# A change to a kernel

A Trainium2 kernel in raw Bass. Each change is traced through the code before it is run; then its result is given, and at the end why.

## The inputs

From the reference program:

~~~python
kernel_name = 'mk_adaln_d1_jaxref_r8_39fba8'
_drawn_inputs = setup_inputs
def setup_inputs(seed: int=0):
    np.random.seed(seed)
    _w = jnp.asarray
    def _L0_attn_setup():
        import jax, jax.numpy as jnp
        import numpy as np
        N_HEADS = 16
        def _alibi_causal_mask(T, n_heads, dtype):
            slopes = (1.0 / jnp.power(2.0, jnp.arange(1, n_heads + 1, dtype=dtype)))[:, None, None]
            idx = jnp.arange(T)
            rel = (idx[None, :] - idx[:, None]).astype(dtype)
            alibi = jnp.tril(rel)
            causal = jnp.where(idx[None, :] > idx[:, None], -jnp.inf, 0.0).astype(dtype)
            return (alibi + causal)[None, :, :] * slopes
        key = jax.random.key(seed)
        ks = jax.random.split(key, 5)
        B, T, C = (2, 256, 128)
        scale = 0.02
        return {'x': jax.random.normal(ks[0], (B, T, C), dtype=jnp.float32), 'W_attn': jax.random.normal(ks[1], (C, 3 * C), dtype=jnp.float32) * scale, 'b_attn': jax.random.normal(ks[2], (3 * C,), dtype=jnp.float32) * scale, 'W_proj': jax.random.normal(ks[3], (C, C), dtype=jnp.float32) * scale, 'b_proj': jax.random.normal(ks[4], (C,), dtype=jnp.float32) * scale}
    _L0_attn_in = _L0_attn_setup()
    def _L0_ffn_setup():
        import jax, jax.numpy as jnp
        import numpy as np
        B, S, D, F_DIM, E, TOPK = (2, 128, 128, 512, 8, 2)
        key = jax.random.key(seed)
        k0, k1, k2, k3 = jax.random.split(key, 4)
        hidden_states = jax.random.normal(k0, (B, S, D), dtype=jnp.float32)
        router_w = jax.random.normal(k1, (E, D), dtype=jnp.float32) * 0.02
        w1 = jax.random.normal(k2, (E, F_DIM, D), dtype=jnp.float32) * 0.02
        w2 = jax.random.normal(k3, (E, D, F_DIM), dtype=jnp.float32) * 0.02
        expert_scale = jnp.ones((E,), dtype=jnp.float32)
        return {'hidden_states': hidden_states, 'router_w': router_w, 'w1': w1, 'w2': w2, 'expert_scale': expert_scale}
    _L0_ffn_in = _L0_ffn_setup()
    _L0_c = _w((lambda *s: np.random.randn(*s).astype(np.float32) * 0.05)(1, 128))
    _L0_wmod = _w((lambda *s: np.random.randn(*s).astype(np.float32) * 0.05)(128, 6 * 128) * 128 ** (-0.5))
    _d = {'L0_attn_x': _L0_attn_in['x'], 'L0_attn_W_attn': _L0_attn_in['W_attn'], 'L0_attn_b_attn': _L0_attn_in['b_attn'], 'L0_attn_W_proj': _L0_attn_in['W_proj'], 'L0_attn_b_proj': _L0_attn_in['b_proj'], 'L0_ffn_router_w': _L0_ffn_in['router_w'], 'L0_ffn_w1': _L0_ffn_in['w1'], 'L0_ffn_w2': _L0_ffn_in['w2'], 'L0_ffn_expert_scale': _L0_ffn_in['expert_scale'], 'L0_c': _L0_c, 'L0_wmod': _L0_wmod}
    _x0 = _d['L0_attn_x']
    _d['L0_attn_x'] = jax.random.normal(jax.random.fold_in(jax.random.key(seed), 1), (1, 2048, 128), dtype=_x0.dtype)
    del _x0
    return _d
def setup_inputs(seed=0):
    import zlib
    import numpy as np
    out = dict(_drawn_inputs(seed))
    spreads = {'L0_ffn_expert_scale': (1.0, 0.6)}
    factors = {'L0_attn_W_attn': 8.0,
     'L0_attn_b_attn': 8.0,
     'L0_attn_W_proj': 8.0,
     'L0_attn_b_proj': 8.0,
     'L0_ffn_router_w': 7.208,
     'L0_ffn_w1': 6.346,
     'L0_ffn_w2': 6.311,
     'L0_c': 5.332,
     'L0_wmod': 5.65}
    for name, (base, spread) in spreads.items():
        noise = np.random.default_rng([zlib.crc32(name.encode()), seed]).standard_normal(out[name].shape)
        drawn = base * np.exp(spread * noise) if base else spread * noise
        out[name] = jnp.asarray(drawn.astype(out[name].dtype))
    for name, factor in factors.items():
        out[name] = (out[name] * factor).astype(out[name].dtype)
    return out
~~~

## The kernel

This version passes the check below. Parts that the changes do not touch are left out, as marked.

~~~python
from contextlib import ExitStack
import numpy as np
import concourse.bass as bass
from concourse import mybir
T, C, H, D = 2048, 128, 16, 8
P = 128
NT = T // P
CW = 512
NC_ = T // CW
TPC = CW // P
HG = 4
G = H // HG
# ... lines 13 to 16 left out
PAIRS = HG // 2
HALF = P // 2
PRODUCTS = 6
ALIBI0 = PRODUCTS * D
MAX0 = ALIBI0 + 4
ROWS1, ROWS2 = MAX0, MAX0 + 3
# ... lines 23 to 34 stand in the diff
    return CW - P * max(0, sb - TPC * j)
def value_parts(j, kbs):
    parts, at_ = [], 0
    for kb in kbs:
# ... lines 39 to 43 left out
    for piece in (parts[:len(parts) // 2], parts[len(parts) // 2:]):
        joined = []
        for kb, a, c0, c1 in piece:
            if joined and joined[-1][0] == kb:
                joined[-1] = (kb, joined[-1][1], joined[-1][2], c1)
            else:
                joined.append((kb, a, c0, c1))
# ... lines 51 to 83 stand in the diff
def turns(p, first, last):
    found = []
    for u in range(2 * NC_ if not last else NC_):
        end = TSTART[u % NC_ + 1] + NTASK * (u // NC_)
# ... lines 88 to 91 left out
        else:
            steps = [q for q in range(NSTEP) if PLAN[first][q][-1] >= end + SETTLE]
            if not steps:
                continue
            at = steps[0]
# ... lines 97 to 111 stand in the diff
    e.sem_inc(s, -n)
class Own:
    def __init__(self, e, s):
        self.e, self.s, self.n = e, s, 0
    def inc(self, ins):
        self.n += 1
        ins.then_inc(self.s, 1)
        return self.n
    def wait(self, n=None):
        self.e.wait_ge(self.s, self.n if n is None else n)
    def reset(self):
        self.wait()
        self.e.sem_inc(self.s, -self.n)
        self.n = 0
def build(nc, a):
    fp32, bf16, fp32r = mybir.dt.float32, mybir.dt.bfloat16, mybir.dt.float32r
    ALU, ACT, AX = mybir.AluOpType, mybir.ActivationFunctionType, mybir.AxisListType
    ds = bass.ds
    with ExitStack() as ctx:
        def sb(name, shape, dt=fp32):
            return ctx.enter_context(nc.sbuf_tensor(name, shape, dt))
# ... lines 133 to 135 left out
        def sem(name):
            return ctx.enter_context(nc.semaphore(name))
        x_sb = sb("x_sb", [P, NT, C])
        ident = sb("ident_sb", [P, P])
# ... lines 140 to 170 left out
        q32 = sb("q32", [P, 2, CW])
# ... lines 172 to 179 left out
        q_aug = under("q_aug", [P, 2, PAIRS, T], bf16)
        w2_hi = sb("w2_hi", [P, E * FC, C], fp32r)
        k_aug = under("k_aug", [P, 2, PAIRS, T], bf16)
        hs_hi = sb("hs_hi", [P, 2, FC, CW], fp32r)
# ... lines 184 to 190 stand in the diff
        maskQ = sb("maskQ", [P, 2, P], bf16)
# ... lines 192 to 198 stand in the diff
        rl = sb("rl", [P, 2, CW // 32])
        yn = sb("yn", [P, G * T])
        lmax = sb("lmax", [P, NT])
# ... lines 202 to 213 left out
        b1 = ctx.enter_context(nc.psum_tensor("b1", [P, RING1, CW], fp32))
        b2 = ctx.enter_context(nc.psum_tensor("b2", [P, RING2, CW], fp32))
        pv = ctx.enter_context(nc.psum_tensor("pv", [P, CW], fp32))
# ... lines 217 to 219 left out
        x_in = [sem(f"x_in{c}") for c in range(NC_)]
        c_in, wmod_in, w_in, mask_in, late_in = sem("c_in"), sem("wmod_in"), sem("w_in"), sem("mask_in"), sem("late_in")
        res_s, piece2_s = sem("res_s"), sem("piece2_s")
        modc_s, bqk_s, gate_ps = sem("modc_s"), sem("bqk_s"), sem("gate_ps")
        dve_s, act_s, pool_s = sem("dve_self"), sem("act_self"), sem("pool_self")
        dve_g, pool_g = sem("dve_group"), sem("pool_group")
        rB_s, rT_s = sem("rB_s"), sem("rT_s")
        silu_c, silbc_s, mod_ps, gate_s = sem("silu_c"), sem("silbc_s"), sem("mod_ps"), sem("gate_s")
        var_s, rstd_s, xn_s, xT_ps, hT_s = sem("var_s"), sem("rstd_s"), sem("xn_s"), sem("xT_ps"), sem("hT_s")
        qk_ps, v_ps, q32_s, v_s, piece_s = sem("qk_ps"), sem("v_ps"), sem("q32_s"), sem("v_s"), sem("piece_s")
        piece_out = [sem(f"piece_out{c}") for c in range(NC_)]
        aug0_in = [sem(f"aug0_in{c}") for c in range(NC_)]
        aug_in, aug_free, const_in = sem("aug_in"), sem("aug_free"), [sem("const_in0"), sem("const_in1")]
        s1_ready, s1_free = sem("s1_ready"), sem("s1_free")
# ... lines 234 to 240 stand in the diff
        pj_ps, x2_s = sem("pj_ps"), sem("x2_s")
        lraw_s = sem("lraw_s")
        w2_dve, lo_s, back_s, acc_s = sem("w2_dve"), sem("lo_s"), sem("back_s"), sem("acc_s")
        ct_ps, ct_s, ct_out, cb_used, comb_s = sem("ct_ps"), sem("ct_s"), sem("ct_out"), sem("cb_used"), sem("comb_s")
        cb_in = [sem(f"cb_in{e}") for e in range(E)]
        hhi_s = sem("hhi_s")
        w1_s, hlo_s = sem("w1_s"), sem("hlo_s")
        lg_ps, lg_s, pe_s, d_s, ed_s = sem("lg_ps"), sem("lg_s"), sem("pe_s"), sem("d_s"), sem("ed_s")
        up_ready, hs_ready, y_ready, y_free = (sem(n) for n in ("up_ready", "hs_ready", "y_ready", "y_free"))
        out_s, stored = sem("out_s"), sem("stored")
# ... lines 251 to 253 left out
        def load_stack(e, g, buf, c0, c1, done):
            t0, t1 = c0 * CW, c1 * CW
            for half in range(2):
                rows_ = slice(HALF * half, HALF * half + ALIBI0)
                for aug, dram in ((q_aug, q_dram), (k_aug, k_dram)):
                    src = dram.rearrange("(g b s d) p t -> g s (d p) b t", b=PAIRS, s=2, d=D)
                    e.dma_start(aug[rows_, buf, :, t0:t1], src[g, half, :, :, t0:t1]).then_inc(done, 16)
        def load_alibi(e, g, buf, done):
            for half in range(2):
                rows_ = slice(HALF * half + ALIBI0, HALF * half + MAX0)
                for k, aug in enumerate((q_aug, k_aug)):
                    src = a["alibi"][k].rearrange("r (g b s) t -> g s r b t", b=PAIRS, s=2)
# ... lines 266 to 276 stand in the diff
            loads[1:1] = [(ident[:, :], a["ident"], w_in), (wqkv[:, :], a["wqkv"], w_in), (bqk[:, :], a["bqk"], w_in),
                          (bv_bc[:, :], a["bv"].to_broadcast([P, C]), w_in)]
            for half in range(2):
# ... lines 280 to 283 left out
            for dst, src, done in loads:
                sp.dma_start(dst, src).then_inc(done, 16)
            def constant_rows(k):
                load_alibi(sp, k, k, const_in[k])
                for half in range(2):
                    sp.dma_start(k_aug[HALF * half + MAX0:HALF * half + ROWS2, k, :, :], a["ones3"][:, 0:PAIRS, :]).then_inc(const_in[k], 16)
# ... lines 290 to 304 left out
            def group(g, first, last):
                for p in range(-1, NSTEP):
                    if p == (START[1] if first else 0) and not last:
                        take(sp, aug_free, 1)
                        load_stack(sp, g + 1, (g + 1) % 2, 0, NC_, aug_in)
                        if not first:
                            load_alibi(sp, g + 1, (g + 1) % 2, aug_in)
                    for u in turns(p, first, last):
                        if first and u == 0:
                            continue
                        take(sp, rows_s, 1)
                        send_rows(sp, u, (g + u // NC_) % 2)
# ... lines 317 to 350 left out
        def _(pe):
            mm = nc.tensor.matmul
# ... lines 353 to 368 left out
            for c in range(NC_):
                pe.wait_ge(hT_s, c + 1)
                for n in range(2):
                    if c:
                        pe.wait_ge(q32_s, 2 * (c - 1) + n + 1)
                    mm(b1[:, n, :], wqkv[:, n * C:(n + 1) * C], hT[:, c * CW:(c + 1) * CW], start=True, stop=True).then_inc(qk_ps, 1)
# ... lines 375 to 382 left out
                if c == 0:
                    pe.wait_ge(silbc_s, 1)
                    pe.wait_ge(modc_s, 1)
                    for n, m in enumerate((2, 5)):
                        last = mm(b1[:, 3, n * C:(n + 1) * C], silbc[:, :], wmod[:, m * C:(m + 1) * C], start=True, stop=True)
                    last.then_inc(gate_ps, 1)
# ... lines 389 to 400 stand in the diff
                t = (TPC * c + i) * P
                for g in range(G):
                    last = mm(banks(c)[0][:, i * C:(i + 1) * C], yn[:, g * T + t:g * T + t + P], wproj[:, g, :], start=(g == 0), stop=(g == G - 1))
# ... lines 404 to 419 left out
            def turn_weights(k):
                pe.wait_ge(comb_s, k + 1)
                out = b1[:, 3, :] if k == 0 else pv[:, :]
                nc.tensor.transpose(out[0:2 * TPC * E, 0:P], comb[:, 2 * TPC * k:2 * TPC * (k + 1), :], ident[:, :]).then_inc(ct_ps, 1)
            def group(g, first, last):
# ... lines 425 to 428 left out
                def mask_out(pair, at_, table, cols):
                    for h, (c0, c1) in enumerate(cols):
                        for half in range(2):
                            k = slice(HALF * half, HALF * half + HALF)
                            ins = mm(pair[half][:, at_ + c0:at_ + c1], identh[k, h, :], table[k, h, c0:c1], start=False, stop=True, skip_group_check=True)
                    return ins
# ... lines 435 to 441 stand in the diff
                        if first and k == 0:
                            pe.wait_ge(const_in[0], 6 * 16)
                        if k == NTASK:
                            take(pe, aug_in, (4 if first else 8) * 16)
                            if first:
# ... lines 447 to 460 stand in the diff
                    take(pe, nmp_s, 1)
                    slot = len(freed) % RING2
                    wait_slot(0)
# ... lines 464 to 474 left out
                def value_part(kb, hh, at_, c0, c1, step_):
                    j = STEPS[step_][0]
                    return mm(pv[32 * hh:32 * hh + 32, c0:c1], v_cur[:, kb, hh, :], probs[:, step_ % 2, hh, at_:at_ + c1 - c0],
                              start=(kb == 0 and c0 == 0), stop=(step_ + 1 == START[j + 1]), skip_group_check=True)
                def value_products(p, b):
# ... lines 480 to 487 stand in the diff
                        for hh in range(HG):
                            ins = value_part(kb, hh, at_, c0, c1, p - 1)
                            if b == 0 and n == 0 and hh == 0 and (p - 1 == 0 or (p - 1 - START[3] in (4, 8, 12))):
                                ins.then_inc(v_used, 1)
                    if b == PAIRS - 1:
                        ins.then_inc(pv_done, 1)
                def scores(p, b):
                    j, kbs = STEPS[p]
                    for half in range(2):
                        wait_slot(half)
                    pair = [b2[:, (len(freed) + half) % RING2, :] for half in range(2)]
                    at_ = 0
# ... lines 500 to 510 left out
                    for half in range(2):
                        n_exp[0] += 1
                        freed.append((exp_done, n_exp[0]))
                def step(p):
                    if p == 0:
# ... lines 516 to 530 stand in the diff
                                    pe.wait_ge(s1_free, n_task[0] + SLOTS)
                                for half in range(2):
                                    project(PROJECT[p], 2 * b + half)
# ... lines 534 to 546 left out
                pe.sem_inc(s1_free, -n_task[0])
                pe.sem_inc(exp_done, -n_exp[0])
            pe.sem_inc(aug_free, 1)
            group(0, True, False)
            pe.sem_inc(aug_free, 1)
            group(1, False, False)
            pe.sem_inc(aug_free, 1)
# ... lines 554 to 566 left out
            def chunk(t0, number):
                def down(e):
                    pe.wait_ge(lo_s, RING1 + FC * (e + 1))
# ... lines 570 to 580 left out
                for e in range(E):
                    if number == 0 and e in LAST_WAY:
                        {"project": lambda c: [project(c, i) for i in range(TPC)], "turn": turn_late, "logits": logits}[LAST_WAY[e]](NC_ - 1)
# ... lines 584 to 589 stand in the diff
                        mm(b1[:, n % RING1, :], lo, h_hi[:, ds(t0, CW)], start=False, stop=True).then_inc(up_ready, 1)
                    if e:
                        down(e - 1)
                    elif number != 0:
                        turn_back()
# ... lines 595 to 601 stand in the diff
            turn_weights(1)
            with pe.Fori(2, NC_) as c:
                chunk(pe.snap(c * CW), None)
            turn_back()
        @block.vector
        def _(dve):
# ... lines 608 to 639 left out
            def gates():
# ... lines 641 to 649 left out
                nc.vector.scalar_tensor_tensor(gate[:, :, :], gsgn[:, :, :], -1.0, gabs[:, :, :], ALU.add, ALU.mult).then_inc(gate_s, 1)
            for c in range(NC_):
                for n in range(2):
                    dve.wait_ge(q32_s, 2 * c + n + 1)
                    nc.vector.tensor_tensor(res[:, n, :], q32[:, n, :], pieces[:, c % 2, n, 0, :], ALU.subtract).then_inc(res_s, 1)
                if c == NC_ - 1:
                    dve.sem_inc(s1_free, 1)
                    biased_values(c)
                for n in range(2):
                    dve.wait_ge(piece2_s, 2 * c + n + 1)
                    nc.vector.tensor_tensor(pieces[:, c % 2, n, 2, :], res[:, n, :], pieces[:, c % 2, n, 1, :], ALU.subtract).then_inc(piece_s, 1)
                if c < NC_ - 1:
                    biased_values(c)
                if c == 0:
# ... lines 664 to 706 stand in the diff
                            mine.wait()
                            nc.vector.tensor_reduce(nmax[:, j % 2, :, :].rearrange("p r h -> p (r h)"), part[:, j % 2, :, 0:j + 1], AX.X, ALU.max,
                                                    negate=True).then_inc(nmax_s, 1)
                dve.sem_inc(s1_ready, -n_task)
                mine.reset()
# ... lines 712 to 715 left out
            def residual(c):
# ... lines 717 to 723 left out
            def keep_logits(c):
# ... lines 725 to 731 left out
            def route(k, part):
                n0, NH = 2 * TPC * k, 2 * TPC
                n = slice(n0, n0 + NH)
                wide = [P, NH, E]
                if part == 0:
                    dve.wait_ge(lraw_s, 2 * (k + 1))
                    step(V.tensor_reduce(lmax[:, n], lraw[:, n, :], AX.X, ALU.max))
                    V.tensor_tensor(lg[:, n, :], lraw[:, n, :], lmax[:, n].unsqueeze(2).to_broadcast(wide), ALU.subtract).then_inc(lg_s, 1)
                if part == 1:
                    dve.wait_ge(pe_s, k + 1)
                    step(V.tensor_reduce(psm[:, n], pr[:, n, :], AX.X, ALU.add))
                    step(V.reciprocal(psm[:, n], psm[:, n]))
                    step(V.tensor_tensor(pr[:, n, :], pr[:, n, :], psm[:, n].unsqueeze(2).to_broadcast(wide), ALU.mult))
                    each = [P, NH, E, E]
                    mine_e = pr[:, n, :].unsqueeze(3).to_broadcast(each)
                    other_e = pr[:, n, :].unsqueeze(2).to_broadcast(each)
                    own.inc(V.tensor_tensor(gt[:, n, :, :], other_e, mine_e, ALU.is_gt))
                    step(V.tensor_tensor(eq[:, n, :, :], other_e, mine_e, ALU.is_equal))
                if part == 2:
                    each = [P, NH, E, E]
                    step(V.tensor_tensor(eq[:, n, :, :], eq[:, n, :, :], tri8[:, None, :, :].to_broadcast(each), ALU.mult))
                    step(V.tensor_tensor(gt[:, n, :, :], gt[:, n, :, :], eq[:, n, :, :], ALU.add))
                    step(V.tensor_reduce(rank[:, n, :], gt[:, n, :, :], AX.X, ALU.add))
                    for b in range(TOPK):
                        step(V.tensor_scalar(hot[:, b, n, :], rank[:, n, :], float(b), None, ALU.is_equal))
                        step(V.tensor_tensor(lg[:, n, :], hot[:, b, n, :], pr[:, n, :], ALU.mult))
                        step(V.tensor_reduce(ptop[:, b, n], lg[:, n, :], AX.X, ALU.add))
                    V.tensor_tensor(wtop[:, 0, n], ptop[:, 1, n], ptop[:, 0, n], ALU.subtract).then_inc(d_s, 1)
                if part == 3:
                    dve.wait_ge(ed_s, k + 1)
                    step(V.tensor_scalar(psm[:, n], wtop[:, 1, n], 1.0, None, ALU.add))
                    step(V.reciprocal(wtop[:, 0, n], psm[:, n]))
                    step(V.tensor_tensor(wtop[:, 1, n], wtop[:, 1, n], wtop[:, 0, n], ALU.mult))
                    for b in range(TOPK):
                        step(V.tensor_tensor(hot[:, b, n, :], hot[:, b, n, :], wtop[:, b, n].unsqueeze(2).to_broadcast(wide), ALU.mult))
                    step(V.tensor_tensor(comb[:, n, :], hot[:, 0, n, :], hot[:, 1, n, :], ALU.add))
                    V.tensor_tensor(comb[:, n, :], comb[:, n, :], scale_bc[:, None, :].to_broadcast(wide), ALU.mult).then_inc(comb_s, 1)
            def keep_weights(k):
                dve.wait_ge(ct_ps, k + 1)
                V.tensor_copy(combT[:, :], (b1[:, 3, :] if k == 0 else pv[:, :])[0:2 * TPC * E, 0:P]).then_inc(ct_s, 1)
# ... lines 772 to 775 left out
            group(False, True)
            def split_w2(e):
                n = slice(e * FC, (e + 1) * FC)
# ... lines 779 to 785 stand in the diff
            def finish(t0):
                take(dve, back_s, 1)
                o = tmp.rearrange("p (i c) -> p i c", c=C)
                mine.inc(V.tensor_tensor(o, b2[:, 2, :].rearrange("p (i c) -> p i c", c=C), gate[:, 1:2, :].to_broadcast([P, TPC, C]), ALU.mult))
                mine.wait()
                V.tensor_tensor(xf[:, ds(t0, CW)], xf[:, ds(t0, CW)], tmp, ALU.add).then_inc(out_s, 1)
                mine.inc(V.memset(tick[:, 2:3], 0.0))
                mine.wait()
            def chunk(t_last, number):
                def add(e):
                    take(dve, cb_in[e], 16)
                    dve.wait_ge(y_ready, e + 1)
                    V.tensor_tensor(acc[:, :] if e == 0 else tmp, b2[:, e % 2, :], combB[e], ALU.mult).then_inc(y_free, 1)
                    mine.inc(V.memset(tick[:, 0:1], 0.0))
                    mine.wait()
                    if e == 0:
                        V.memset(tick[:, 3:4], 0.0).then_inc(cb_used, 1)
                    else:
                        V.tensor_tensor(acc[:, :], acc[:, :], tmp, ALU.add).then_inc(cb_used, 1)
                        mine.inc(V.memset(tick[:, 1:2], 0.0))
                        mine.wait()
                for e in range(E):
                    for f in range(FC):
                        n = e * FC + f
                        dve.wait_ge(hs_ready, n + 1)
                        V.tensor_tensor(hs_lo[:, e % 2, f, :], probs[:, e % 2, f, :], hs_hi[:, e % 2, f, :].bitcast(fp32), ALU.subtract).then_inc(lo_s, 1)
                    if e:
                        add(e - 1)
                    elif number != 0:
# ... lines 815 to 821 stand in the diff
                        if e == 3:
                            keep_logits(NC_ - 1)
                            route(1, 0)
# ... lines 825 to 829 left out
                V.memset(tick[:, 4:5], 0.0).then_inc(acc_s, 1)
                dve.sem_inc(y_ready, -E)
                dve.sem_inc(hs_ready, -E * FC)
# ... lines 833 to 840 left out
        def _(act):
            for dst, src, done in ((ccol[:, :], a["ccol"], c_in), (wmod[:, :], a["wmod"], wmod_in)):
                act.dma_start(dst, src).then_inc(done, 16)
# ... lines 844 to 863 left out
            for c in range(NC_):
# ... lines 865 to 875 left out
                for n in range(2):
                    act.wait_ge(res_s, 2 * c + n + 1)
                    nc.scalar.activation(pieces[:, c % 2, n, 1, :], res[:, n, :], ACT.Copy).then_inc(piece2_s, 1)
                if c + 2 < NC_:
                    scale_tokens(c + 2)
            def route_exp(k, b):
                n = slice(2 * TPC * k, 2 * TPC * (k + 1))
                if b == 0:
                    act.wait_ge(lg_s, k + 1)
                    nc.scalar.activation(pr[:, n, :], lg[:, n, :], ACT.Exp).then_inc(pe_s, 1)
# ... lines 886 to 892 stand in the diff
                    copy = nc.scalar.activation(rows[:, u % 2, :], b2[0:3 * HG, (n2 - 1) % RING2, 0:CW // 2].bitcast(bf16), ACT.Copy)
                    if first and u == 0:
                        own.inc(copy)
                        own.wait()
                        send_rows(act, 0, 0)
                    else:
                        copy.then_inc(rows_s, 1)
                for u in turns(-1, first, last):
                    n2 += 1
                    turned(u, n2)
                for p in range(NSTEP + 1):
                    if p < NSTEP:
                        w = PASS2[p] // HG
                        if p >= 2:
                            act.wait_ge(pv_done, p - 1)
                        for hh in range(HG):
                            n2 += 1
                            act.wait_ge(s2_ready, n2)
                            nc.scalar.activation(probs[:, p % 2, hh, 0:w], b2[:, (n2 - 1) % RING2, 0:w], ACT.Exp).then_inc(exp_done, 1)
                        for u in turns(p, first, last):
                            n2 += 1
                            turned(u, n2)
                    if last and p in TURN:
# ... lines 916 to 932 stand in the diff
                    if number == 0 and f == 0 and LAST_WAY.get(e) == "turn":
                        features(NC_ - 1, 1)
# ... lines 935 to 940 left out
                act.sem_inc(up_ready, -E * FC)
# ... lines 942 to 946 left out
        def _(pool):
            own = Own(pool, pool_s)
            norms = [0]
            def deviation(c, setup=False):
                norms[0] += 1
                pool.wait_ge(var_s, norms[0])
                n = slice(TPC * c, TPC * (c + 1))
                own.inc(nc.gpsimd.tensor_scalar(rstd[:, n], mv[:, n, 1], EPS, None, ALU.add))
                own.wait()
                if setup:
                    own.inc(nc.gpsimd.tensor_tensor(rstd[:, n], rstd[:, n], neg_half[:, 0:TPC], ALU.pow))
                    own.wait()
                    own.inc(nc.gpsimd.tensor_tensor(nmr[:, n], rstd[:, n], mv[:, n, 0], ALU.mult))
                    own.wait()
                    nc.gpsimd.tensor_scalar(nmr[:, n], nmr[:, n], -1.0, None, ALU.mult).then_inc(rstd_s, 1)
                else:
                    nc.gpsimd.tensor_tensor(rstd[:, n], rstd[:, n], neg_half[:, 0:TPC], ALU.pow).then_inc(rstd_s, 1)
# ... lines 964 to 971 left out
            nc.gpsimd.tensor_copy(maskQ[:, :, :], diag32[:, 1, :, :]).then_inc(masks_s, 1)
# ... lines 973 to 979 left out
            nc.gpsimd.tensor_tensor(wproj[:, :, :], wproj[:, :, :], gate[:, 0:1, :].to_broadcast([P, G, C]), ALU.mult).then_inc(wp_s, 1)
# ... lines 981 to 986 left out
                values(q, 0)
            mine = Own(pool, pool_g)
# ... lines 989 to 1010 stand in the diff
                        cut_maxima(u)
# ... lines 1012 to 1025 stand in the diff
                            if not last:
                                values(q, g + 1)
                    if last and p in HIGH:
                        c = HIGH[p]
                        pool.wait_ge(hT_s, NC_ + c + 1)
                        t = slice(CW * c, CW * (c + 1))
                        nc.gpsimd.tensor_copy(h_hi[:, t], hT[:, t]).then_inc(hhi_s, 1)
                    if last and p in W1_AT:
                        e = W1_AT.index(p)
                        if e == 0:
                            pool.wait_ge(late_in, 5 * 16)
                        w = slice(e * F, (e + 1) * F)
                        own.inc(nc.gpsimd.tensor_copy(w1_hi[:, w], w1T[:, w]))
                        own.wait()
                        nc.gpsimd.tensor_tensor(w1_lo[:, w], w1T[:, w], w1_hi[:, w].bitcast(fp32), ALU.subtract).then_inc(w1_s, 1)
                mine.reset()
            group(0, True, False)
# ... lines 1043 to 1050 stand in the diff
                own.wait()
                nc.gpsimd.tensor_tensor(w2_lo[:, n, :], w2T[:, n, :], w2_hi[:, n, :].bitcast(fp32), ALU.subtract).then_inc(w2_pool, 1)
                if e == 3:
# ... lines 1054 to 1098 left out
~~~

## The check

Each version is built for the chip and then run in the instruction-level simulator with its race detector on. The run must end, and the outputs must be finite and agree with the reference within bounds. A version can fail by a data race, a semaphore race, a deadlock, NaN or inf, wrong values, a read of memory that it has not written, or a refusal by the build. The simulator fills memory that was never written with NaN and refuses most reads of bytes that still belong to an earlier tile. The race detector takes semaphore waits and drains, with what follows from them, as order. Queue order serves between TensorE's matmuls and transposes, except in the row-tile case below; on another engine it does not order a compute instruction's write after an earlier compute instruction's read, whatever the distance. It also counts as data races, when nothing orders them, two engines on one PSUM bank and 32-partition quadrant, reads included; two matmuls from different row tiles of one tiling mode into one bank and quadrant; and two Pool instructions in which different Q7 cores both read or both write the same 16 partitions, the cores being counted from each operand's start partition. A wait on an engine's compute instruction covers its earlier compute instructions. Most reads of SBUF or PSUM bytes last written under another tensor's name are refused, padding included.

## Change 1, to the kernel above

~~~diff
--- before.py
+++ after.py
@@ -23,12 +23,14 @@
 STEPS = [(j, kbs) for j in range(NC_) for kbs in [[kb] for kb in range(TPC * j)] + [[TPC * j], [TPC * j + 1, TPC * j + 3], [TPC * j + 2]]]
 NSTEP = len(STEPS)
 START = [[s[0] for s in STEPS].index(j) for j in range(NC_)] + [NSTEP]
-TASKS = [(j, c, r, b) for j in range(NC_) for c in range(j + 1) for r in range(TPC) for b in range(PAIRS)]
-TSTART = [TPC * PAIRS * j * (j + 1) // 2 for j in range(NC_ + 1)]
+def task_rows(j, c):
+    return [(r,) for r in range(TPC)] if c < j else [(0, 1), (2,), (3,)]
+TASKS = [(j, c, rs, b) for j in range(NC_) for c in range(j + 1) for rs in task_rows(j, c) for b in range(PAIRS)]
 NTASK = len(TASKS)
-LEAD = 44
-FIRST_LEAD = 7
+TSTART = [[t[0] for t in TASKS].index(j) for j in range(NC_)] + [NTASK]
 SETTLE = 4
+AHEAD = 4
+LEAD = NTASK - TSTART[NC_ - 1] + SETTLE + AHEAD
 RING1, RING2 = 4, 3
 SLOTS = 2
 def width(j, sb):
@@ -51,33 +53,21 @@
         halves.append(joined)
     return halves
 VALUE_PARTS = [value_parts(j, kbs) for j, kbs in STEPS]
-OVER = 80
 PASS2 = [HG * sum(width(j, kb) for kb in kbs) for j, kbs in STEPS]
-PASS2_END = [sum(PASS2[:p]) for p in range(NSTEP + 1)]
-def task_width(k):
-    j, c, r, _ = TASKS[k % NTASK]
-    return (r + 1) * P if c == j else CW
-def vector_work(k):
-    return sum(2 * task_width(i) + OVER for i in range(k))
 def plan(first):
     if first:
-        knots = [(PASS2_END[START[j]], vector_work(TSTART[j + 1] + SETTLE + (6 if j else FIRST_LEAD))) for j in range(NC_)]
-        knots.append((PASS2_END[NSTEP], vector_work(NTASK + LEAD)))
+        knots = [(PAIRS * START[j], TSTART[j + 1] + SETTLE + AHEAD) for j in range(NC_)] + [(PAIRS * NSTEP, NTASK + LEAD)]
     else:
-        knots = [(0, vector_work(LEAD)), (PASS2_END[NSTEP], vector_work(NTASK + LEAD))]
-    k, rows_ = 0 if first else LEAD, []
+        knots = [(0, LEAD), (PAIRS * NSTEP, NTASK + LEAD)]
+    rows_ = []
     for p in range(NSTEP):
         row = []
         for b in range(PAIRS):
-            x = PASS2_END[p] + b * PASS2[p] // PAIRS
+            x = PAIRS * p + b + 1
             for (x0, y0), (x1, y1) in zip(knots, knots[1:]):
                 if x0 <= x <= x1:
-                    want = y0 + (y1 - y0) * (x - x0) / (x1 - x0)
-            while k < NTASK + LEAD and vector_work(k + 1) <= want:
-                k += 1
-            if p == NSTEP - 1 and b == PAIRS - 1:
-                k = NTASK + LEAD
-            row.append(k)
+                    want = y0 + (y1 - y0) * (x - x0) // (x1 - x0)
+            row.append(want)
         rows_.append(row)
     return rows_
 PLAN = {first: plan(first) for first in (True, False)}
@@ -97,15 +87,19 @@
         if at == p:
             found.append(u)
     return found
-NORM_AT = ((2, 3), (START[1] + 2, 0), (START[2] + 3, 1), (START[3] + 2, 2))
-PROJECT = {19: 0, 21: 1, 27: 2}
-TURN = {22: 0, 24: 1, 31: 2}
-LOGITS = {24: 0, 25: 1, 32: 2}
-HIGH = {23: 0, 24: 1, 31: 2}
-ROUTE = {26: 0, 29: 1, 30: 2, 33: 3}
-ROUTE_EXP = {27: 0, 32: 1}
+COPY_AT = {START[1]: 0, START[2]: 1, START[3]: 2, NSTEP: 3}
+UNITS = [(g, j) for j in range(NC_) for g in range(G)]
+SUMS_AT = [17, 17, 18, 18, 19, 20, 20, 21, 22, 22, 23, 24, 29, 30, 32]
+NORM_AT = [p + 1 for p in SUMS_AT]
+PROJECT = {20: 0, 23: 1, 27: 2}
+RESIDUAL = {p + 1: c for p, c in PROJECT.items()}
+TURN = {23: 0, 26: 1, 30: 2}
+HIGH = {24: 0, 27: 1, 31: 2}
+LOGITS = {25: 0, 28: 1, 32: 2}
+ROUTE = {29: 0, 31: 1, 32: 2, 34: 3}
+ROUTE_EXP = {30: 0, 33: 1}
 W1_AT = [4, 6, 8, 10, 12, 14, 16, 18]
-WEIGHTS_AT = NSTEP - 1
+WEIGHTS_AT = NSTEP
 LAST_WAY = {2: "project", 3: "turn", 4: "logits"}
 def take(e, s, n):
     e.wait_ge(s, n)
@@ -184,7 +178,7 @@
         part = sb("part", [P, 2, TPC * HG, NC_])
         nmax = sb("nmax", [P, 2, TPC, HG])
         nres = sb("nres", [P, 2, TPC, HG])
-        nmp = sb("nmp", [P, 2, TPC, 3, HG], bf16)
+        nmp = sb("nmp", [P, 2, TPC, HG, 3], bf16)
         identb = sb("identb", [P, P], bf16)
         diag32 = early[:, 12 * C:16 * C].rearrange("p (a h k) -> p a h k", a=2, h=2)
         identh = sb("identh", [P, 2, P], bf16)
@@ -192,7 +186,6 @@
         maskT = sb("maskT_sb", [P, 2, P], bf16)
         rows = sb("rows", [3 * HG, 2, CW], bf16)
         tick = sb("tick", [P, 32])
-        yT = q32
         yB = res[:, :, :].rearrange("p k (b q) -> p k b q", q=32)
         late = pieces[:, :, :, :, :].rearrange("p a b c t -> p (a b c t)").bitcast(fp32)
         yN = late[:, 0:2 * CW].rearrange("p (k b q) -> p k b q", k=2, q=32)
@@ -234,7 +227,7 @@
         nmax_s, nmp_s = sem("nmax_s"), sem("nmp_s")
         s2_ready, exp_done = sem("s2_ready"), sem("exp_done")
         rows_s, rows_in = sem("rows_s"), [sem("rows_in0"), sem("rows_in1")]
-        pv_done, yT_pe, yT_dve, rl_s, yn_s = sem("pv_done"), sem("yT_pe"), sem("yT_dve"), sem("rl_s"), sem("yn_s")
+        pv_done, yT_s, rl_s, yn_s = sem("pv_done"), sem("yT_s"), sem("rl_s"), sem("yn_s")
         v_used, v_ready = sem("v_used"), sem("v_ready")
         masks_s = sem("masks_s")
         wp_s, w2_pool = sem("wp_s"), sem("w2_pool")
@@ -266,11 +259,13 @@
                     e.dma_start(aug[rows_, buf, :, :], src[g, half]).then_inc(done, 16)
         def send_rows(e, u, buf):
             t0 = (u % NC_) * CW
-            for i in range(3):
-                for half in range(2):
-                    row = HALF * half + MAX0 + i
-                    n = HG * i + PAIRS * half
-                    e.dma_start(q_aug[row:row + 1, buf, :, t0:t0 + CW], rows[n:n + PAIRS, u % 2, :]).then_inc(rows_in[u % 2], 16)
+            for half in range(2):
+                for b in range(PAIRS):
+                    row, n = HALF * half + MAX0, 3 * (PAIRS * half + b)
+                    e.dma_start(q_aug[row:row + 3, buf, b, t0:t0 + CW], rows[n:n + 3, u % 2, :]).then_inc(rows_in[u % 2], 16)
+        def unit_y(n):
+            g, j = UNITS[n]
+            return yn[:, g * T + j * CW:g * T + j * CW + CW]
         @block.sync
         def _(sp):
             loads = [(x_sb[:, TPC * c:TPC * (c + 1), :], x_v[:, TPC * c:TPC * (c + 1), :], x_in[c]) for c in range(NC_)]
@@ -389,12 +384,11 @@
             pe.wait_ge(gate_s, 1)
             pe.wait_ge(mask_in, 7 * 16)
             pe.wait_ge(masks_s, 2)
-            pe.sem_inc(yT_pe, 1)
             def banks(c):
                 return (b1[:, 0, :], b1[:, 1, :], b1[:, 2, :]) if c < NC_ - 1 else (pv[:, :], b2[:, 2, :], pv[:, :])
             def project(c, i):
                 if i == 0:
-                    pe.wait_ge(yn_s, NC_ * (G - 1) + c + 1)
+                    pe.wait_ge(yn_s, G * (c + 1))
                     pe.wait_ge(wp_s, 1)
                     if 0 < c < NC_ - 1:
                         pe.wait_ge(x2_s, c)
@@ -435,7 +429,7 @@
                 def pass1(upto):
                     while at[0] < upto:
                         k = at[0]
-                        j, c, r, b = TASKS[k % NTASK]
+                        j, c, rs, b = TASKS[k % NTASK]
                         buf = (g + k // NTASK) % 2
                         if first and k < NTASK and k == TSTART[j]:
                             pe.wait_ge(aug0_in[j], 4 * 16)
@@ -447,14 +441,17 @@
                                 pe.wait_ge(const_in[1], 6 * 16)
                         n_task[0] += 1
                         pe.wait_ge(s1_free, n_task[0])
-                        w = (r + 1) * P if c == j else CW
                         pair = [b1[:, 2 * (k % SLOTS) + half, :] for half in range(2)]
-                        for half in range(2):
-                            n = slice(HALF * half, HALF * half + ROWS1)
-                            t = j * CW + r * P
-                            ins = mm(pair[half][:, 0:w], q_aug[n, buf, b, t:t + P], k_aug[n, buf, b, c * CW:c * CW + w], start=True, stop=True)
-                        if c == j:
-                            ins = mask_out(pair, r * P, maskQ, ((0, P), (HALF, P)))
+                        at_ = 0
+                        for r in rs:
+                            w = (r + 1) * P if c == j else CW
+                            for half in range(2):
+                                n = slice(HALF * half, HALF * half + ROWS1)
+                                t = j * CW + r * P
+                                ins = mm(pair[half][:, at_:at_ + w], q_aug[n, buf, b, t:t + P], k_aug[n, buf, b, c * CW:c * CW + w], start=True, stop=True)
+                            if c == j:
+                                ins = mask_out(pair, at_ + r * P, maskQ, ((0, P), (HALF, P)))
+                            at_ += w
                         ins.then_inc(s1_ready, 1)
                         at[0] += 1
                 def turn(u):
@@ -480,8 +477,8 @@
                     j, kbs = STEPS[p - 1]
                     if b == 0:
                         pe.wait_ge(exp_done, HG * p)
-                        if kbs[0] == 0:
-                            take(pe, yT_pe, 1)
+                        if kbs[0] == 0 and (g or j):
+                            pe.wait_ge(yT_s, NC_ * g + j)
                         if kbs[0] == TPC * j:
                             take(pe, v_ready, 1)
                     for n, (kb, at_, c0, c1) in enumerate(VALUE_PARTS[p - 1][b]):
@@ -516,15 +513,19 @@
                         for u in turns(-1, first, last):
                             pass1(TSTART[u + 1] + SETTLE)
                             turn(u)
+                            pass1(TSTART[u + 1] + SETTLE + AHEAD)
                     if p < NSTEP:
                         j, kbs = STEPS[p]
                         for b in range(PAIRS):
                             if p == START[j] and b == 0:
-                                take(pe, rows_in[j % 2], 6 * 16)
+                                take(pe, rows_in[j % 2], HG * 16)
                             scores(p, b)
-                            if p >= 1:
+                            pass1(min(PLAN[first][p][b], NTASK) if last else PLAN[first][p][b])
+                            if p >= 1 and p - 1 not in START[first:NC_]:
                                 value_products(p, b)
-                            pass1(min(PLAN[first][p][b], NTASK) if last else PLAN[first][p][b])
+                            elif p >= 1 and b == PAIRS - 1:
+                                for half in range(PAIRS):
+                                    value_products(p, half)
                             if last and p in PROJECT:
                                 if p == min(PROJECT) and b == 0:
                                     assert at[0] == NTASK
@@ -584,6 +585,8 @@
                     for f in range(FC):
                         n = e * FC + f
                         pe.wait_ge(lo_s, n + 1)
+                        if number == 0 and n == RING1 - 1:
+                            pe.wait_ge(ct_s, 1)
                         hi, lo = w1_hi[:, n * P:(n + 1) * P], w1_lo[:, n * P:(n + 1) * P]
                         mm(b1[:, n % RING1, :], hi, h_hi[:, ds(t0, CW)], start=True, stop=False)
                         mm(b1[:, n % RING1, :], hi, h_lo[:, ds(t0, CW)], start=False, stop=False)
@@ -595,7 +598,6 @@
                 down(E - 1)
                 pe.sem_inc(lo_s, -E * FC)
                 pe.sem_inc(y_free, -E)
-            pe.wait_ge(ct_s, 1)
             chunk(0, 0)
             pe.wait_ge(hlo_s, NC_)
             chunk(CW, 1)
@@ -664,43 +666,49 @@
                     gates()
             dve.wait_ge(v_s, NC_)
             dve.sem_inc(s1_free, 1)
-            def norm_a(j):
-                take(dve, yT_dve, 1)
-                k = j % 2
-                mine.inc(nc.vector.transpose(yB[:, k, :, :].rearrange("p b q -> p (b q)"), yT[:, k, :]))
+            def sums(n):
+                g, j = UNITS[n]
+                dve.wait_ge(yT_s, NC_ * g + j + 1)
+                if n >= 2:
+                    dve.wait_ge(yn_s, n - 1)
+                k = n % 2
+                mine.inc(nc.vector.transpose(yB[:, k, :, :].rearrange("p b q -> p (b q)"), unit_y(n)))
                 mine.wait()
                 nc.vector.reciprocal(rl[:, k, :], yB[:, k, :, D]).then_inc(rl_s, 1)
-            def norm_b(j):
+            def spread_back(n):
                 take(dve, rB_s, 1)
-                k = j % 2
+                k = n % 2
                 nc.vector.transpose(yB[:, k, :, :].rearrange("p b q -> p (b q)"), yN[:, k, :, :].rearrange("p b q -> p (b q)")).then_inc(rT_s, 1)
             mine = Own(dve, dve_g)
             def group(first, last):
                 n_task, at = 0, 0 if first else LEAD
-                for p in range(-1, NSTEP):
-                    if p >= 0:
-                        for base, j in NORM_AT:
-                            if p == base and not (first and j == 3):
-                                norm_a(j)
-                            if p == base + 2 and not (first and j == 3):
-                                norm_b(j)
-                    upto = PLAN[first][p][-1] if p >= 0 else 0
+                for p in range(-1, NSTEP + 1):
+                    upto = PLAN[first][p][-1] if 0 <= p < NSTEP else 0
                     if last:
                         upto = min(upto, NTASK)
-                        for way, do in ((PROJECT, residual), (LOGITS, keep_logits), (ROUTE, lambda part_: route(0, part_))):
+                        for way, do in ((RESIDUAL, residual), (LOGITS, keep_logits), (ROUTE, lambda part_: route(0, part_))):
                             if p in way:
                                 do(way[p])
+                        for n in range(len(SUMS_AT)):
+                            if p == NORM_AT[n]:
+                                spread_back(n)
+                        for n in range(len(SUMS_AT)):
+                            if p == SUMS_AT[n]:
+                                sums(n)
                         if p == WEIGHTS_AT:
                             keep_weights(0)
                     while at < upto:
                         k = at % NTASK
-                        j, c, r, b = TASKS[k]
+                        j, c, rs, b = TASKS[k]
                         n_task += 1
                         dve.wait_ge(s1_ready, n_task)
-                        w = (r + 1) * P if c == j else CW
-                        slot = 2 * (k % SLOTS)
-                        dst = part[:, j % 2, :, c].rearrange("p (r s b) -> p r s b", s=2, b=PAIRS)[:, r, :, b]
-                        nc.vector.tensor_reduce(dst, b1[:, slot:slot + 2, 0:w], AX.X, ALU.max).then_inc(s1_free, 1)
+                        slot, at_ = 2 * (k % SLOTS), 0
+                        for r in rs:
+                            w = (r + 1) * P if c == j else CW
+                            dst = part[:, j % 2, :, c].rearrange("p (r s b) -> p r s b", s=2, b=PAIRS)[:, r, :, b]
+                            ins = nc.vector.tensor_reduce(dst, b1[:, slot:slot + 2, at_:at_ + w], AX.X, ALU.max)
+                            at_ += w
+                        ins.then_inc(s1_free, 1)
                         at += 1
                         if k + 1 == TSTART[j + 1]:
                             mine.inc(nc.vector.memset(tick[:, 0:1], 0.0))
@@ -779,7 +787,7 @@
                 own.inc(V.tensor_copy(w2_hi[:, n, :], w2T[:, n, :]))
                 own.wait()
                 V.tensor_tensor(w2_lo[:, n, :], w2T[:, n, :], w2_hi[:, n, :].bitcast(fp32), ALU.subtract).then_inc(w2_dve, 1)
-            norm_a(3)
+            sums(NC_ * G - 1)
             split_w2(0)
             mine.reset()
             xf = x_sb[:, :, :].rearrange("p n c -> p (n c)")
@@ -815,7 +823,7 @@
                         finish(t_last)
                     if number == 0:
                         if e == 0:
-                            norm_b(3)
+                            spread_back(NC_ * G - 1)
                             split_w2(1)
                         if e == 1:
                             residual(NC_ - 1)
@@ -886,7 +894,7 @@
                 else:
                     act.wait_ge(d_s, k + 1)
                     nc.scalar.activation(wtop[:, 1, n], wtop[:, 0, n], ACT.Exp).then_inc(ed_s, 1)
-            def group(first, last):
+            def group(g, first, last):
                 n2 = 0
                 def turned(u, n2):
                     act.wait_ge(s2_ready, n2)
@@ -916,17 +924,16 @@
                         features(TURN[p], 1)
                     if last and p in ROUTE_EXP:
                         route_exp(0, ROUTE_EXP[p])
-                    if p in START[1:]:
-                        j = START.index(p) - 1
+                    if p in COPY_AT:
+                        j = COPY_AT[p]
                         act.wait_ge(pv_done, p)
-                        nc.scalar.activation(yT[:, j % 2, :], pv[:, :], ACT.Copy).then_inc(yT_dve, 1)
-                        nc.scalar.activation(tick[:, 8 + j:9 + j], ident[:, 0:1], ACT.Copy).then_inc(yT_pe, 1)
+                        nc.scalar.activation(yn[:, g * T + j * CW:g * T + j * CW + CW], pv[:, :], ACT.Copy).then_inc(yT_s, 1)
                 act.sem_inc(s2_ready, -n2)
                 act.sem_inc(pv_done, -NSTEP)
-            group(True, False)
-            group(False, False)
-            group(False, False)
-            group(False, True)
+            group(0, True, False)
+            group(1, False, False)
+            group(2, False, False)
+            group(3, False, True)
             def chunk(number):
                 for n in range(E * FC):
                     e, f = divmod(n, FC)
@@ -989,22 +996,21 @@
             def cut_maxima(u):
                 take(pool, nmax_s, 1)
                 k = u % 2
-                mine.inc(nc.gpsimd.tensor_copy(nmp[:, k, :, 0, :], nmax[:, k, :, :]))
+                mine.inc(nc.gpsimd.tensor_copy(nmp[:, k, :, :, 0], nmax[:, k, :, :]))
                 mine.wait()
-                mine.inc(nc.gpsimd.tensor_tensor(nres[:, k, :, :], nmax[:, k, :, :], nmp[:, k, :, 0, :], ALU.subtract))
+                mine.inc(nc.gpsimd.tensor_tensor(nres[:, k, :, :], nmax[:, k, :, :], nmp[:, k, :, :, 0], ALU.subtract))
                 mine.wait()
-                mine.inc(nc.gpsimd.tensor_copy(nmp[:, k, :, 1, :], nres[:, k, :, :]))
+                mine.inc(nc.gpsimd.tensor_copy(nmp[:, k, :, :, 1], nres[:, k, :, :]))
                 mine.wait()
-                nc.gpsimd.tensor_tensor(nmp[:, k, :, 2, :], nres[:, k, :, :], nmp[:, k, :, 1, :], ALU.subtract).then_inc(nmp_s, 1)
-            def spread(j):
+                nc.gpsimd.tensor_tensor(nmp[:, k, :, :, 2], nres[:, k, :, :], nmp[:, k, :, :, 1], ALU.subtract).then_inc(nmp_s, 1)
+            def spread(n):
                 take(pool, rl_s, 1)
-                k = j % 2
+                k = n % 2
                 nc.gpsimd.tensor_copy(yN[:, k, :, :], rl[:, k, :].unsqueeze(2).to_broadcast([P, CW // 32, 32])).then_inc(rB_s, 1)
-            def normal(j, g):
+            def normal(n):
                 take(pool, rT_s, 1)
-                k = j % 2
-                nc.gpsimd.tensor_tensor(yn[:, ds(g * T + j * CW, CW)], yT[:, k, :], yB[:, k, :, :].rearrange("p b q -> p (b q)"),
-                                        ALU.mult).then_inc(yn_s, 1)
+                k = n % 2
+                nc.gpsimd.tensor_tensor(unit_y(n), unit_y(n), yB[:, k, :, :].rearrange("p b q -> p (b q)"), ALU.mult).then_inc(yn_s, 1)
             def group(g, first, last):
                 for p in range(-1, NSTEP + 1):
                     for u in turns(p, first, last):
@@ -1012,14 +1018,14 @@
                     if p == 1:
                         take(pool, v_used, 1)
                         values(3, g)
-                    if last and p in PROJECT:
-                        deviation(PROJECT[p])
-                    for base, j in NORM_AT:
-                        if not (first and j == 3):
-                            if p == base + 1:
-                                spread(j)
-                            if p == base + 3:
-                                normal(j, g - 1 if j == 3 else g)
+                    if last and p in RESIDUAL:
+                        deviation(RESIDUAL[p])
+                    for n in range(len(SUMS_AT) if last else 0):
+                        if p == NORM_AT[n]:
+                            normal(n)
+                    for n in range(len(SUMS_AT) if last else 0):
+                        if p == SUMS_AT[n]:
+                            spread(n)
                     for q in range(3):
                         if p == START[3] + TPC * (q + 1) + 1:
                             take(pool, v_used, 1)
@@ -1043,8 +1049,8 @@
             group(1, False, False)
             group(2, False, False)
             group(G - 1, False, True)
-            spread(3)
-            normal(3, G - 1)
+            spread(NC_ * G - 1)
+            normal(NC_ * G - 1)
             for e in range(2, E):
                 n = slice(e * FC, (e + 1) * FC)
                 own.inc(nc.gpsimd.tensor_copy(w2_hi[:, n, :], w2T[:, n, :]))
~~~

### Trace

1. Hunks in order.
- Constants: `task_rows` merges rows 0 and 1 of a diagonal block; `TASKS`, `TSTART`, `LEAD`, `AHEAD` and a linear `plan` change.
- Schedule tables: `COPY_AT`, `UNITS`, `SUMS_AT`, `NORM_AT`, `PROJECT`, `RESIDUAL`, `TURN`, `ROUTE`; `WEIGHTS_AT` becomes NSTEP.
- Buffers: `nmp` is [.., HG, 3]; `yT` (q32) goes.
- Semaphores: `yT_s` replaces `yT_pe`/`yT_dve`.
- `send_rows`: four DMAs of three rows.
- PE: `project` wait, `pass1` packing, `yT_s` wait, order of `value_products` and `pass1`, `rows_in` count, `ct_s` wait moved into the chunk.
- DVE: `sums`, `spread_back`, packed reduces. ACT: copy of `pv` into `yn`. Pool: `cut_maxima` layout, `spread`, in-place `normal`.

2. Counts. `STEPS` gives 3, 7, 11, 15 steps, so START = [0, 3, 10, 21, 36]. Tasks per j are 6, 14, 22, 30, so TSTART = [0, 6, 20, 42, 72] and LEAD = 72-42+8 = 38. The first plan has knots (0,14), (6,28), (20,50), (42,80), (72,110) and ends at 110 = NTASK+LEAD. The others give 38+x, hence 40+2p at the end of step p. NTASK and LEAD are even, so slot alternation across groups holds.

3. Packed task. For rs=(0,1), row 0 takes columns 0:128 and row 1 takes 128:384, under 512. Row 0's mask lands at 0, row 1's at 128+128=256, which is its last 128 columns. Does row 1's `start=True` spoil row 0? The Trainium skill's PSUM page says it clears bits in the bank, not data, and row 0 has already received its mask. Row 1's mask adds onto bits that row 1 set. The two halves are different row tiles, in separate banks `2 * (k % SLOTS) + half`; packing keeps that.

4. Reduces. Two `tensor_reduce` read 0:128 and 128:384 and write different `part` rows; only the last increments `s1_free`. A wait on it covers the earlier one. The `memset` with `mine.wait()` still covers all of them before `nmax`. Reuse of `part[:, j % 2]` comes two blocks later, at least six tasks away, ordered through `s1_free` and `s1_ready`.

5. Maxima. `part` orders heads as (r s b), so `nmp` row 3h+i has h = 2*half+b, and `n = 3 * (PAIRS * half + b)` matches. Destination and source are both [3, 512]; the matching K rows are all `ones3`, so piece order is free. Four DMAs times 16 equals `HG * 16` = 64. First-group turns fall at steps -1, 2, 8, 19, then 21 and 28 for the next group's u=4, 5. Takes fall at 0, 3, 10, 21, so each parity of `rows_in` and `rows` is drained before reuse. Later groups turn u=2 at 3 and u=3 at 18, then, except in the last group, 21 and 28; the same holds.

6. `pv` hazard. ACT's copy at START[j] waits `pv_done` and increments `yT_s` on completion. PE's first product of (g,j) waits `yT_s >= 4g+j`, exactly the number of copies so far; only g=j=0 skips. At the group wrap, 4(g-1)+4 = 4g. No write to `pv` overtakes the copy.

7. Do the deferred products deadlock? At p=START[j]+1, PE issues `scores(p,1)` first. With three banks it needs the exp of index 4p, which waits `pv_done >= p-1`; that was incremented in PE's step p-1. ACT's copy at p-1 needs the same count. It moves.

8. `pass1` before `value_products`: does it wait on a DVE stuck behind values? In the last group DVE reaches 72 tasks at p=16 (40+32), before any `sums` at 17. So no reduce waits behind a normalization. Pool's `cut_maxima(3)` falls at 18 (40+36=76) and needs work DVE finished at 16.

9. Normalization chain: `sums(n)` gives `rl_s`, then `spread(n)`, `rB_s`, `spread_back(n)` next step, `rT_s`, `normal(n)`, `yn_s`. At step 18 DVE runs `spread_back(0)`, `spread_back(1)`, then `sums(2)` waiting `yn_s >= 1`. Pool at 18 does `normal` before `spread`, so it supplies that. Step 20: `sums(6)` waits for `normal(4)`, whose `spread_back(4)` runs earlier in step 20. Step 22: `sums(9)` waits for `normal(7)`, likewise. Last: `sums(15)` waits `yT_s >= 16` and `yn_s >= 14`; `normal(13)` is at 31.

10. Buffers in that chain. `yB[k]` is rewritten after `yn_s >= n-1`, so `normal(n-2)` has read it. `rl[k]` is covered by Pool's earlier `spread`. `yN[k]` is covered since Pool took `rT_s` of n-2 first. The reciprocal's read precedes `spread_back` through `rl_s` and `rB_s`. Pool overwrites `unit_y` only after DVE's transpose, through `mine.wait()` and `rl_s`. ACT writes every `yn` slice under `yn` first; all operands are SBUF for Pool.

11. Can two outstanding increments confuse `take`? At 17 `rl_s` may stand at 2. Both increments come from DVE in order, and the subtraction commutes, so the first wait needs the first increment and the second needs both. How the detector views that subtraction is not printed; it remains a small risk.

12. Project. PE at 20 waits `yn_s >= 4`; normals 0-3 end at 19. At 23 it needs 8, done at 22; at 27 it needs 12, done at 25. `x2_s` follows from `RESIDUAL` at 21 and 24. The assertion `at[0] == NTASK` holds from 16. Routing: logits end at 32, but `route(0,0)` at 29 needs only chunks 0 and 1 (25, 28). Exp at 30, part 1 at 31, part 2 at 32, exp at 33, part 3 at 34.

13. `ct_s` moved: does n=0..2 overwrite unread banks? PE's `turn_weights` earlier waited `comb_s`, after DVE's reads of the projection and logits banks. Bank 3 is first written at n=3, which now waits `ct_s >= 1`. DVE's loop now reaches p=36, where `keep_weights(0)` stands. PE's call of `turn_weights(0)` is in left-out lines; the printed lines show no conflict.

14. Weighing: no race, cycle or wrong index follows from a printed line. The riskiest new access is the in-place `yn` product beside `yB` reuse, closed by `dve.wait_ge(yn_s, n - 1)` and `rl_s`. The forecast is a pass, with doubt left for the paired takes and the unseen weight turn.

Verdict before the run: it passes the check (chance of passing: 77 in 100).

### Result

The version passed the check. It also gave the right result on a Trainium2 chip.

## Why change 1 passed

A near version failed with a data race:

~~~text
PsumBankConflict: PSUM bank conflict (core 0): PE WRITE(b1) and the earlier DVE READ(b1) both use PSUM bank 3, partitions 0-31, and nothing orders them: the earlier instruction is DVE instruction #529 and engine PE is only synchronized with DVE instructions through #528.
Prior Instruction I-7078 : DVE TensorCopy wait:S[ct_ps]>=1 out=[dt.float32@combT_set:[[128, 64], [1, 128]]] in=[dt.float32@b1_set+1536:[[2048, 64], [1, 128]]]  update:S[ct_s]++1
[cut]
~~~

From that version to this one:

~~~diff
--- before.py
+++ after.py
@@ -586,4 +586,6 @@
                         n = e * FC + f
                         pe.wait_ge(lo_s, n + 1)
+                        if number == 0 and n == RING1 - 1:
+                            pe.wait_ge(ct_s, 1)
                         hi, lo = w1_hi[:, n * P:(n + 1) * P], w1_lo[:, n * P:(n + 1) * P]
                         mm(b1[:, n % RING1, :], hi, h_hi[:, ds(t0, CW)], start=True, stop=False)
~~~

The tightest spot is `b1` bank 3. `keep_weights(0)` on the Vector engine copies `b1[:, 3, :]` into `combT` and increments `ct_s`. The first chunk's matmul at n = 3 (`n % RING1`) writes that bank.

The change deletes `pe.wait_ge(ct_s, 1)` before `chunk(0, 0)` and puts `pe.wait_ge(ct_s, 1)` under `number == 0 and n == RING1 - 1`, ahead of that write. It also moves `keep_weights(0)` to step NSTEP, and the DVE loop is now `range(-1, NSTEP + 1)`, whose last step is NSTEP, so that it is reached. Products 0 to 2 use banks 0 to 2 and may start before the copy.

The near version lacks only the moved wait. Its message names the pair: the TensorCopy `in=[dt.float32@b1_set+1536` (3 × 512, so bank 3; 64 partitions), DVE #529, against a PE write, with PE synchronized only through #528. So `pe.wait_ge(lo_s, n + 1)` did not cover the copy. Likely the first `RING1` waits are met by an initial credit, as `RING1 + FC * (e + 1)` in `down` suggests; its setting is not printed.

The rule comes from the check and the message: two engines on one bank and quadrant need an order, a read against a write included. The PSUM skill page states the same hazard for the chip. The near version on a chip: not run.

The trace in hindsight. Step 13 decided the case: it found bank 3 first written in the chunk at n = 3, behind `ct_s >= 1`. Step 14 nevertheless named the `yn` product as the riskiest access, while the near version's fault lay at step 13's place.

Recounted: START [0, 3, 10, 21, 36], TSTART [0, 6, 20, 42, 72], LEAD 38; `sums(6)` needs `yn_s` of 5, which `normal(4)` supplies at step 20.

The pass settles step 11's doubt over paired `take` calls for the simulator. Step 13 rested on the left-out call of `turn_weights(0)`, step 7 on the left-out `wait_slot`, and step 5's turn at -1 on left-out lines of `turns`.

To carry over. When a wait before a loop moves into it, find the first iteration that writes the bank the awaited read uses, and check that the wait stands ahead of that write and that no semaphore already there is trusted to cover it.
